# A change to a kernel

A Trainium2 kernel in Tile for eight cores. Each change is traced through the code before it is run; then its result is given, and at the end why.

## The reference

~~~python
import numpy as np
import jax
import jax.numpy as jnp
def _softmax(x, axis=-1):
    return jax.nn.softmax(x, axis=axis)
def _gelu(x):
    return jax.nn.gelu(x, approximate=True)
def _silu(x):
    return jax.nn.silu(x)
def _sigmoid(x):
    return jax.nn.sigmoid(x)
def _layernorm(x, axis=-1, eps=1e-05):
    m = jnp.mean(x, axis=axis, keepdims=True)
    v = jnp.var(x, axis=axis, keepdims=True)
    return (x - m) / jnp.sqrt(v + eps)
def _scatter_add(tgt, idx, src, axis=0):
    return tgt.at[idx].add(src)
def _segment_sum(src, seg, n):
    return jax.ops.segment_sum(src, seg, n)
kernel_name = 'mk_adaln_d1_jaxref_r8_377d10'
def setup_float32(seed: int=0):
    np.random.seed(seed)
    _w = jnp.asarray
    def _L0_attn_setup():
        import jax, jax.numpy as jnp
        import numpy as np
        B, T, C = (4, 512, 128)
        key = jax.random.key(0)
        x = jax.random.normal(key, (B, T, C), dtype=jnp.float32)
        return {'x': x}
    _L0_attn_in = _L0_attn_setup()
    def _L0_ffn_setup():
        import jax, jax.numpy as jnp
        import numpy as np
        B, SEQ, D, E, F = (4, 128, 128, 8, 512)
        CAPACITY = 2
        key = jax.random.key(0)
        ks = jax.random.split(key, 8)
        x = jax.random.normal(ks[0], (B, SEQ, D), jnp.float32)
        gate_weight = jax.random.normal(ks[1], (E, D), jnp.float32) * 0.006
        W1 = jax.random.normal(ks[2], (E, D, F), jnp.float32) * (1.0 / np.sqrt(D))
        b1 = jnp.zeros((E, F), jnp.float32)
        W2 = jax.random.normal(ks[3], (E, F, D), jnp.float32) * (1.0 / np.sqrt(F))
        b2 = jnp.zeros((E, D), jnp.float32)
        Ws1 = jax.random.normal(ks[4], (D, F), jnp.float32) * (1.0 / np.sqrt(D))
        bs1 = jnp.zeros((F,), jnp.float32)
        Ws2 = jax.random.normal(ks[5], (F, D), jnp.float32) * (1.0 / np.sqrt(F))
        bs2 = jnp.zeros((D,), jnp.float32)
        return {'x': x, 'gate_weight': gate_weight, 'W1': W1, 'b1': b1, 'W2': W2, 'b2': b2, 'Ws1': Ws1, 'bs1': bs1, 'Ws2': Ws2, 'bs2': bs2}
    _L0_ffn_in = _L0_ffn_setup()
    _L0_c = _w((lambda *s: np.random.randn(*s).astype(np.float32) * 0.05)(2, 128))
    _L0_wmod = _w((lambda *s: np.random.randn(*s).astype(np.float32) * 0.05)(128, 6 * 128) * 128 ** (-0.5))
    _d = {'L0_attn_x': _L0_attn_in['x'], 'L0_ffn_gate_weight': _L0_ffn_in['gate_weight'], 'L0_ffn_W1': _L0_ffn_in['W1'], 'L0_ffn_b1': _L0_ffn_in['b1'], 'L0_ffn_W2': _L0_ffn_in['W2'], 'L0_ffn_b2': _L0_ffn_in['b2'], 'L0_ffn_Ws1': _L0_ffn_in['Ws1'], 'L0_ffn_bs1': _L0_ffn_in['bs1'], 'L0_ffn_Ws2': _L0_ffn_in['Ws2'], 'L0_ffn_bs2': _L0_ffn_in['bs2'], 'L0_c': _L0_c, 'L0_wmod': _L0_wmod}
    _x0 = _d['L0_attn_x']
    _d['L0_attn_x'] = jax.random.normal(jax.random.fold_in(jax.random.key(0), 1), (2, 2048, 128), dtype=_x0.dtype)
    del _x0
    return _d
def reference_float32(L0_attn_x, L0_ffn_gate_weight, L0_ffn_W1, L0_ffn_b1, L0_ffn_W2, L0_ffn_b2, L0_ffn_Ws1, L0_ffn_bs1, L0_ffn_Ws2, L0_ffn_bs2, L0_c, L0_wmod):
    def _L0_attn_ref(x):
        import jax, jax.numpy as jnp
        import numpy as np
        B, T, C = (4, 512, 128)
        t = x.shape[1]
        tril = jnp.tril(jnp.ones((t, t), dtype=x.dtype))
        wei = jnp.where(tril == 0, -jnp.inf, jnp.zeros((t, t), dtype=x.dtype))
        wei = jax.nn.softmax(wei, axis=-1)
        out = jnp.einsum('ts,bsc->btc', wei, x)
        return out
    def _L0_ffn_ref(x, gate_weight, W1, b1, W2, b2, Ws1, bs1, Ws2, bs2):
        import jax, jax.numpy as jnp
        import numpy as np
        B, SEQ, D, E, F = (4, 128, 128, 8, 512)
        CAPACITY = 2
        Bb, s, Dd = x.shape
        Ee = gate_weight.shape[0]
        xf = x.reshape(-1, Dd)
        S = xf.shape[0]
        logits = xf @ gate_weight.T
        scores = jax.nn.softmax(logits, axis=-1).T
        k = S * CAPACITY
        vals, idx = jax.lax.top_k(scores.reshape(-1), k)
        eidx = idx // S
        tidx = idx % S
        gate = jnp.zeros((Ee, S), x.dtype).at[eidx, tidx].add(vals)
        h = jax.nn.gelu(jnp.einsum('sd,edf->esf', xf, W1) + b1[:, None, :], approximate=True)
        y = jnp.einsum('esf,efd->esd', h, W2) + b2[:, None, :]
        out = jnp.einsum('es,esd->sd', gate, y)
        shared = jax.nn.gelu(xf @ Ws1 + bs1, approximate=True) @ Ws2 + bs2
        out = out + shared
        return out.reshape(Bb, s, Dd)
    x = L0_attn_x
    mod = (_silu(L0_c) @ L0_wmod).reshape(L0_c.shape[0], 6, 1, -1)
    sa, ca, ga, sb, cb, gb = (mod[:, 0], mod[:, 1], mod[:, 2], mod[:, 3], mod[:, 4], mod[:, 5])
    ga = (2 * (ga >= 0) - 1) * jnp.maximum(jnp.abs(ga), 0.25)
    gb = (2 * (gb >= 0) - 1) * jnp.maximum(jnp.abs(gb), 0.25)
    h = _layernorm(x, axis=-1) * (1 + ca) + sa
    x = x + ga * _L0_attn_ref(h)
    h = _layernorm(x, axis=-1) * (1 + cb) + sb
    x = x + gb * _L0_ffn_ref(h, L0_ffn_gate_weight, L0_ffn_W1, L0_ffn_b1, L0_ffn_W2, L0_ffn_b2, L0_ffn_Ws1, L0_ffn_bs1, L0_ffn_Ws2, L0_ffn_bs2)
    return x
_drawn_inputs = setup_float32
def setup_float32(seed=0):
    import zlib
    import numpy as np
    out = dict(_drawn_inputs(seed))
    spreads = {'L0_ffn_b1': (0.0, 2.0),
     'L0_ffn_b2': (0.0, 0.8),
     'L0_ffn_bs1': (0.0, 0.515),
     'L0_ffn_bs2': (0.0, 0.34)}
    factors = {}
    for name, (base, spread) in spreads.items():
        noise = np.random.default_rng([zlib.crc32(name.encode()), seed]).standard_normal(out[name].shape)
        drawn = base * np.exp(spread * noise) if base else spread * noise
        out[name] = jnp.asarray(drawn.astype(out[name].dtype))
    for name, factor in factors.items():
        out[name] = (out[name] * factor).astype(out[name].dtype)
    return out
def setup_inputs():
    return {k: jnp.asarray(v).astype(jnp.bfloat16) for k, v in setup_float32(0).items()}
def reference(**inputs):
    out = reference_float32(**{k: v.astype(jnp.float32) for k, v in inputs.items()})
    return jax.tree.map(lambda v: v.astype(jnp.bfloat16), out)
~~~

## The kernel

This version passes the check below.

~~~python
import numpy as np
import ml_dtypes
from concourse import mybir
import concourse.bass as bass
AF = mybir.ActivationFunctionType
ALU = mybir.AluOpType
AX = mybir.AxisListType
F32 = mybir.dt.float32
BF = mybir.dt.bfloat16
I16 = mybir.dt.int16
T = 512
KTOP = 8192.0
D = 128
E = 8
ALPHA = 0.25
RG = [list(range(8))]
def input_shard_spec():
    return {
        "L0_attn_x": ("core_a", ("core_b", "hbm"), None),
        "L0_c": ("core_a", None),
    }
def _tables():
    bf = ml_dtypes.bfloat16
    p = np.arange(128)
    caus = np.zeros((8, 128, 8, 128), np.float32)
    pref = np.zeros((8, 33, 4, 128), np.float32)
    pref[:, 32] = 1.0
    for r in range(8):
        for j in range(4):
            inv = 1.0 / (512 * (r % 4) + 4 * p + j + 1.0)
            caus[r, :, j, :] = (p[:, None] <= p[None, :]) * inv[None, :]
            caus[r, :, 4 + j, :] = (p[:, None] < p[None, :]) * inv[None, :]
            for s in range(8):
                if s // 4 == r // 4 and s < r:
                    pref[r, s, j, :] = inv
    f32c = np.zeros((128, 196), np.float32)
    f32c[:, :128] = np.eye(128) - 1.0 / 128
    f32c[:, 128:160] = np.repeat(np.eye(32), 4, axis=0)
    f32c[:, 160:192] = np.repeat(np.arange(32)[:, None] > np.arange(32)[None, :], 4, axis=0)
    f32c[:, 192:196] = np.arange(128)[:, None] % 4 == np.arange(4)[None, :]
    cst = np.zeros((128, 520), np.uint16)
    cst[:, :392] = f32c.view(np.uint16)
    cst[:, 392:] = np.eye(128).astype(bf).view(np.uint16)
    return (caus.reshape(8, 128, 1024).astype(bf), pref.reshape(8, 33, 512).astype(bf), cst.view(bf))
def kernel(tc, ins, outs):
    nc = tc.nc
    ET = mybir.EngineType
    caus_np, pref_np, cst_np = _tables()
    caus_d = nc.inline_tensor(caus_np, "tab_caus")
    pref_d = nc.inline_tensor(pref_np, "tab_pref")
    cst_d = nc.inline_tensor(cst_np, "tab_cst")
    with tc.sbuf_pool(name="sb", bufs=1) as sb, tc.sbuf_pool(name="wk", bufs=4) as wk, \
            tc.psum_pool(name="psb", bufs=2) as psb, tc.psum_pool(name="psy", bufs=2) as psy, \
            tc.psum_pool(name="psa", bufs=1) as psa, tc.psum_pool(name="psm", bufs=1) as psm:
        slots = sb.tile([8, 128], BF, name="slots")
        hall = [sb.tile([128, 8, 32], F32, name=f"hall{k}") for k in range(2)]
        every = [sb.tile([128, 8, n * D], BF, name=f"every{k}") for k, n in enumerate((2, 2))]
        with tc.collective(replica_groups=RG, shared_outs=[t[:] for t in (slots, *hall, *every)], sems=6) as cc:
            with tc.manual_schedule(engines={ET.PE, ET.DVE, ET.Activation, ET.SP, ET.Pool}):
                _body(tc, cc, ins, outs, (caus_d, pref_d, cst_d), sb, wk, psb, psy, psa, psm, slots, hall, every)
class _Plan:
    LAT = {"PE": 0.2, "ACT": 0.15, "DVE": 0.13, "Pool": 0.15, "SP": 0.1}
    AHEAD = {"PE": 0.2, "ACT": 0.1, "DVE": 0.3, "Pool": 1.2, "SP": 0.0}
    def __init__(self):
        self.ops = {}
    def add(self, name, eng, dur, prio, fn, deps=(), t0=0.0, tail=0.0):
        assert name not in self.ops
        self.ops[name] = dict(eng=eng, dur=dur, prio=prio, fn=fn, deps=list(deps), t0=t0, tail=tail)
    def run(self):
        left, end, free, order = dict(self.ops), {}, {e: 0.0 for e in self.LAT}, []
        while left:
            best = None
            for eng in self.LAT:
                cand = []
                for n, o in left.items():
                    if o["eng"] == eng and all(d in end for d in o["deps"]):
                        r = o["t0"]
                        for d in o["deps"]:
                            p = self.ops[d]
                            same = p["eng"] == eng and eng in ("PE", "ACT", "Pool") and not p["tail"]
                            r = max(r, end[d] + p["tail"] + (0.0 if same else self.LAT[p["eng"]]))
                        cand.append((max(r, free[eng]), n, o))
                if not cand:
                    continue
                first = min(c[0] for c in cand)
                s, n, o = min((c for c in cand if c[0] <= first + (self.AHEAD[eng] if c[2]["prio"] < 0 else 0.0)),
                              key=lambda c: (c[2]["prio"], c[0]))
                if best is None or s < best[0]:
                    best = (s, n, o)
            s, n, o = best
            end[n] = s + o["dur"]
            free[o["eng"]] = end[n]
            order.append((s, len(order), n))
            del left[n]
        for s, _, n in sorted(order):
            self.ops[n]["fn"]()
        return order
def _after(tc, later, earlier):
    tc.add_manual_dep(later.ins, earlier.ins.name,
                      mybir.DependencyInfo(mybir.DependencyClass.Sync, mybir.DependencyReason.DATA),
                      reason="keep the DMA queues free for the exchange")
def _body(tc, cc, ins, outs, tabs, sb, wk, psb, psy, psa, psm, slots, hall, every):
    nc = tc.nc
    V, S, P, G = nc.vector, nc.scalar, nc.tensor, nc.gpsimd
    x, c, wmod = ins["L0_attn_x"], ins["L0_c"], ins["L0_wmod"]
    caus_d, pref_d, cst_d = tabs
    sem_x, sem_h0, sem_h1, *sem_o = cc.sems
    xt = sb.tile([128, 4, D], BF, name="xt")
    nc.sync.dma_start(out=xt[:], in_=x[0].rearrange("(p j) d -> p j d", j=4))
    cT = sb.tile([128, 1], BF, name="cT")
    nc.scalar.dma_start(out=cT[:], in_=c[:, :].rearrange("o d -> d o"))
    wm = sb.tile([128, 768], BF, name="wm")
    nc.sync.dma_start(out=wm[:], in_=wmod[:, :])
    b1 = sb.tile([128, 9, 512], BF, name="b1")
    b1v = lambda lo, hi: b1[:, lo:hi].rearrange("p e f -> p (e f)").bitcast(F32)
    G.memset(b1v(0, 5), 0.0)
    eps = sb.tile([128, 1], F32, name="eps")
    V.memset(eps[:], 1e-5)
    pre = sb.tile([128, 1], F32, name="pre")
    S.activation(out=pre[:], in_=eps[:], func=AF.Gelu_apprx_tanh)
    ones = sb.tile([128, 512], BF, name="ones")
    V.memset(ones[:], 1.0)
    V.memset(b1v(5, 9), 0.0)
    tiny = sb.tile([128, 1], F32, name="tiny")
    V.memset(tiny[:], 1e-30)
    mhalf = sb.tile([128, 2], F32, name="mhalf")
    V.memset(mhalf[:], -0.5)
    sg8 = sb.tile([33, 128], BF, name="sg8")
    V.memset(sg8[:], 0.0)
    gw = sb.tile([8, D], BF, name="gw")
    cst = sb.tile([128, 520], BF, name="cst")
    nc.sync.dma_start(out=cst[:], in_=cst_d[:, :])
    nc.sync.dma_start(out=gw[:], in_=ins["L0_ffn_gate_weight"][:, :])
    f32c = cst[:, 0:392].bitcast(F32)
    ident = cst[:, 392:520]
    NW = (2, 3, 4)
    w1 = [sb.tile([128, n, 512], BF, name=f"w1_{i}") for i, n in enumerate(NW)]
    w2 = [sb.tile([128, n, 4, D], BF, name=f"w2_{i}") for i, n in enumerate((1, 4, 4))]
    w1x = lambda e: w1[0][:, e] if e < 2 else (w1[1][:, e - 2] if e < 5 else w1[2][:, e - 5])
    w2x = lambda e: w2[0][:, 0] if e == 0 else w2[1 + (e - 1) // 4][:, (e - 1) % 4]
    nc.sync.dma_start(out=w1[0][:, 0, :], in_=ins["L0_ffn_Ws1"][:, :])
    nc.sync.dma_start(out=w1[0][:, 1, :], in_=ins["L0_ffn_W1"][0])
    pid = nc.sync.partition_id()
    caus = sb.tile([128, 1024], BF, name="caus")
    nc.sync.dma_start(out=caus[:], in_=caus_d[bass.ds(pid, 1), :, :].rearrange("o p f -> (o p) f"))
    pref = sb.tile([33, 512], BF, name="pref")
    nc.sync.dma_start(out=pref[:], in_=pref_d[bass.ds(pid, 1), :, :].rearrange("o p f -> (o p) f"))
    nc.sync.dma_start(out=w1[1][:], in_=ins["L0_ffn_W1"][1:4].rearrange("e d f -> d e f"))
    G.dma_start(out=b1[0:1, 0, :], in_=ins["L0_ffn_bs1"][:].unsqueeze(0))
    G.dma_start(out=b1[0:1, 1:9, :], in_=ins["L0_ffn_b1"][:, :].unsqueeze(0))
    iot = sb.tile([128, 32, 4], I16, name="iot")
    G.iota(iot[:], pattern=[[1, 32], [0, 4]], base=0, channel_multiplier=0)
    b2 = sb.tile([33, D], BF, name="b2")
    G.memset(b2[:], 0.0)
    gT = sb.tile([33, 4, 128], BF, name="gT")
    G.memset(gT[:].rearrange("p j t -> p (j t)").bitcast(F32), 0.0)
    G.memset(gT[32:33], 1.0)
    ones32 = sb.tile([128, 128], BF, name="ones32")
    V.memset(ones32[:], 1.0 / (128 * ALPHA))
    onesf = sb.tile([32, 128], F32, name="onesf")
    V.memset(onesf[:], 1.0)
    acc = psa.tile([128, 4, D], F32, name="acc")
    for _ in range(5):
        P.matmul(acc[:], ones[:, 0:128], ones[:], start=True, stop=True)
    st1 = sb.tile([128, 4, 6], F32, name="st1")
    mv1 = sb.tile([128, 4, 2], F32, name="mv1")
    rs1 = sb.tile([128, 2, 4], F32, name="rs1")
    th = sb.tile([128, 1], F32, name="th")
    hc = sb.tile([128, 1], F32, name="hc")
    sil = sb.tile([128, 1], F32, name="sil")
    parts = sb.tile([128, 3], BF, name="parts")
    S.activation(out=th[:], in_=cT[:], func=AF.Tanh, scale=0.5)
    V.bn_stats(out=st1[:, 0], in_=xt[:, 0])
    V.tensor_scalar(out=hc[:], in0=cT[:], scalar1=0.5, scalar2=None, op0=ALU.mult)
    V.scalar_tensor_tensor(out=sil[:], in0=th[:], scalar=1.0, in1=hc[:], op0=ALU.add, op1=ALU.mult)
    V.bn_stats(out=st1[:, 1], in_=xt[:, 1])
    V.tensor_copy(out=parts[:, 0:1], in_=sil[:])
    V.bn_stats(out=st1[:, 2], in_=xt[:, 2])
    V.tensor_tensor(out=parts[:, 1:2], in0=sil[:], in1=parts[:, 0:1], op=ALU.subtract)
    rem = sb.tile([128, 1], F32, name="rem")
    V.tensor_tensor(out=rem[:], in0=sil[:], in1=parts[:, 0:1], op=ALU.subtract)
    V.bn_stats(out=st1[:, 3], in_=xt[:, 3])
    V.tensor_tensor(out=parts[:, 2:3], in0=rem[:], in1=parts[:, 1:2], op=ALU.subtract)
    for j in range(4):
        V.bn_aggr(out=mv1[:, j], in_=st1[:, j])
    S.activation(out=rs1[:, 0], in_=mv1[:, :, 1], func=AF.Sqrt, bias=eps[:], scale=1.0)
    modp = psy.tile([128, 512], F32, name="modp", tag="y")
    for k in range(2):
        P.matmul(modp[:, 0:384], parts[:, k:k + 1].broadcast_to([128, 128]), wm[:, 0:384], start=k == 0, stop=False,
                 skip_group_check=True)
    P.matmul(modp[:, 256:384], parts[:, 2:3].broadcast_to([128, 128]), wm[:, 256:384], start=False, stop=True,
             skip_group_check=True)
    colp = psm.tile([128, 512], F32, name="colp", tag="m")
    for i, base in enumerate((384, 512)):
        for k in range(3):
            P.matmul(colp[:, i:i + 1], wm[:, base:base + 128], parts[:, k:k + 1], start=k == 0, stop=k == 2)
    for k in range(3):
        P.matmul(colp[:, 256:384], parts[:, k:k + 1].broadcast_to([128, 128]), wm[:, 640:768], start=k == 0, stop=k == 2)
    gtp = psy.tile([128, 8], BF, name="gtp", tag="y")
    P.transpose(gtp[:], gw[:], ident[0:8, 0:8])
    gtc = sb.tile([128, 8], F32, name="gtc")
    S.activation(out=gtc[:], in_=gtp[:], func=AF.Copy)
    P.matmul(acc[:], ident, xt[:], start=True, stop=False, skip_group_check=True)
    def busy(pool, tag, n):
        w = pool.tile([128, 512], F32, name="busy", tag=tag)
        for _ in range(n):
            P.matmul(w[:], ones[:, 0:128], ones[:], start=True, stop=True)
    def gain(bank, name, dt):
        g2 = bank[:, 256:384]
        ab = sb.tile([128, 128], F32, name=name + "a")
        S.activation(out=ab[:], in_=g2, func=AF.Abs)
        sg = sb.tile([128, 128], F32, name=name + "s")
        S.activation(out=sg[:], in_=g2, func=AF.Sign, bias=tiny[:])
        g = sb.tile([128, 128], dt, name=name)
        return g, lambda: V.scalar_tensor_tensor(out=g[:], in0=ab[:], scalar=0.25, in1=sg[:], op0=ALU.max, op1=ALU.mult)
    gab, fa = gain(modp, "ga", F32)
    cols = sb.tile([128, 2], F32, name="cols")
    V.reciprocal(out=rs1[:, 1], in_=rs1[:, 0])
    xn = sb.tile([128, 4, D], BF, name="xn")
    totp = psy.tile([128, 512], F32, name="totp", tag="y")
    for j in range(4):
        V.tensor_scalar(out=xn[:, j], in0=xt[:, j], scalar1=mv1[:, j, 0:1], scalar2=rs1[:, 1, j:j + 1],
                        op0=ALU.subtract, op1=ALU.mult)
        P.matmul(totp[0:1, 0:128], ones[:, 0:1], xn[:, j], start=j == 0, stop=j == 3)
        if j == 0:
            V.tensor_scalar(out=cols[:, 0:1], in0=colp[:, 0:1], scalar1=1.0 / (128 * ALPHA), scalar2=None, op0=ALU.mult)
            V.tensor_scalar(out=cols[:, 1:2], in0=colp[:, 1:2], scalar1=1.0, scalar2=None, op0=ALU.add)
            A16 = sb.tile([128, 128], BF, name="A16")
            A32 = sb.tile([128, 128], F32, name="A32")
            G.tensor_scalar(out=A32[:], in0=f32c[:, 0:128], scalar1=cols[:, 1:2], scalar2=cols[:, 0:1], op0=ALU.mult, op1=ALU.add)
            S.activation(out=A16[:], in_=f32c[:, 0:128], func=AF.Identity, scale=cols[:, 1:2], bias=cols[:, 0:1])
    gbb, fb = gain(colp, "gb", BF)
    fa()
    Gr = sb.tile([128, 128], BF, name="Gr")
    V.scalar_tensor_tensor(out=Gr[:], in0=modp[:, 128:256], scalar=1.0, in1=gab[:], op0=ALU.add, op1=ALU.mult)
    tot = sb.tile([1, 128], BF, name="tot")
    totc = V.tensor_copy(out=tot[:], in_=totp[0:1, 0:128])
    cc.remote_dma_broadcast_einops(slots[:], tot[:], remote_sem=sem_x, repeat="R p f -> S (R p) f")
    xg = sb.tile([128, 4, D], BF, name="xg")
    for i in (0, 2):
        V.tensor_tensor(out=xg[:, i:i + 2], in0=xn[:, i:i + 2], in1=Gr[:].unsqueeze(1).broadcast_to([128, 2, 128]), op=ALU.mult)
    V.tensor_tensor(out=sg8[32:33], in0=modp[32:33, 0:128], in1=gab[32:33], op=ALU.mult)
    S.activation(out=pre[:], in_=eps[:], func=AF.Gelu_apprx_tanh)
    late = [nc.sync.dma_start(out=w1[2][:], in_=ins["L0_ffn_W1"][4:8].rearrange("e d f -> d e f")),
            nc.sync.dma_start(out=w2[0][:, 0], in_=ins["L0_ffn_Ws2"][:, :].rearrange("(p c) d -> p c d", c=4)),
            nc.sync.dma_start(out=w2[1][:], in_=ins["L0_ffn_W2"][0:4].rearrange("e (p c) d -> p e c d", c=4)),
            nc.sync.dma_start(out=b2[0:8], in_=ins["L0_ffn_b2"][:, :]),
            nc.sync.dma_start(out=b2[32:33], in_=ins["L0_ffn_bs2"][:].unsqueeze(0)),
            nc.sync.dma_start(out=w2[2][:], in_=ins["L0_ffn_W2"][4:8].rearrange("e (p c) d -> p e c d", c=4))]
    for d in late:
        _after(tc, d, totc)
    w1t = sb.tile([128, 9, 512], BF, name="w1t")
    def transform(e0, n=1, between=lambda: None):
        wp = psb.tile([128, 2, 512], F32, name="wp", tag="big")
        for i in range(n):
            if i:
                between()
            P.matmul(wp[:, i], A16[:], w1x(e0 + i), start=True, stop=False)
            P.matmul(wp[:, i], ones32[:], b1[:, e0 + i], start=False, stop=True)
        return lambda: S.activation(out=w1t[:, e0:e0 + n], in_=wp[:, 0:n], func=AF.Copy)
    transform(0, 2)()
    for i in range(4):
        for j in range(4):
            m = j if i <= j else 4 + j
            P.matmul(acc[:, j], caus[:, m * 128:(m + 1) * 128], xg[:, i], start=False, stop=False, skip_group_check=True)
    gwh = sb.tile([128, 2, 8], BF, name="gwh")
    fb()
    cc.wait_inc(sem_x, 16, acquire=[slots[:]])
    V.tensor_tensor(out=sg8[0:8], in0=slots[:], in1=Gr[0:8], op=ALU.mult)
    for j in range(4):
        P.matmul(acc[:, j], pref[:, j * 128:(j + 1) * 128], sg8[:], start=False, stop=True, skip_group_check=True)
    transform(2, 2)()
    gwp = psm.tile([128, 8], F32, name="gwp", tag="m")
    P.matmul(gwp[:], A32[:], gtc[:], start=True, stop=True)
    transform(4, 2)()
    st2 = sb.tile([128, 4, 6], F32, name="st2")
    mv2 = sb.tile([128, 4, 2], F32, name="mv2")
    rs2 = sb.tile([128, 2, 4], F32, name="rs2")
    z = sb.tile([128, 4, D], BF, name="z")
    zT = sb.tile([128, 4, 128], BF, name="zT")
    zps = [psy.tile([128, 2, 128], BF, name="zp", tag="y") for _ in range(2)]
    for hf in (0, 2):
        for j in (hf, hf + 1):
            V.bn_stats(out=st2[:, j], in_=acc[:, j])
        for j in (hf, hf + 1):
            V.bn_aggr(out=mv2[:, j], in_=st2[:, j])
        V.tensor_scalar(out=rs2[:, 0, hf:hf + 2], in0=mv2[:, hf:hf + 2, 1], scalar1=1e-5, scalar2=None, op0=ALU.add)
        G.tensor_tensor(out=rs2[:, 1, hf:hf + 2], in0=rs2[:, 0, hf:hf + 2], in1=mhalf[:], op=ALU.pow)
    def zrow(j):
        V.tensor_scalar(out=z[:, j], in0=acc[:, j], scalar1=mv2[:, j, 0:1], scalar2=rs2[:, 1, j:j + 1],
                        op0=ALU.subtract, op1=ALU.mult)
    def turn(j):
        P.transpose(zps[j // 2][:, j % 2], z[:, j], ident)
    def lift(hf):
        V.tensor_scalar(out=zT[:, 2 * hf:2 * hf + 2], in0=zps[hf][:], scalar1=ALPHA, scalar2=None, op0=ALU.add)
    for j in range(4):
        zrow(j)
    turn(0)
    evac67 = transform(6, 2, between=lambda: [turn(j) for j in (1, 2, 3)])
    lift(0)
    V.tensor_copy(out=gwh[:, 0], in_=gwp[:])
    V.tensor_tensor(out=gwh[:, 1], in0=gwp[:], in1=gwh[:, 0], op=ALU.subtract)
    lift(1)
    evac67()
    w2g = sb.tile([128, 9, 4, D], BF, name="w2g")
    b2g = sb.tile([33, D], BF, name="b2g")
    plan = _Plan()
    add = plan.add
    zTf = zT[:].rearrange("p j t -> p (j t)")
    w1v = w1t[:].rearrange("d e (p c) -> d e c p", c=4)
    hp_, h_, yp_ = {}, {}, {}
    ys = sb.tile([128, 4, 4, D], BF, name="ys")
    accs = [sb.tile([128, D], F32, name=f"accs{j}") for j in range(4)]
    o = sb.tile([128, 4, D], BF, name="o")
    gate = sb.tile([128, 4, 8], F32, name="gate")
    gate16 = sb.tile([128, 4, 8], BF, name="gate16")
    units = [[(0, 0), (1, 0)], [(2, 0), (3, 0)]] + [[(0, e), (1, e)] for e in range(1, 9)]
    units += [[(j, e), (j, e + 1)] for j in (2, 3) for e in (1, 3, 5, 7)]
    bank = {2: 0, 3: 0, 4: 1, 5: 1, 6: 2, 7: 2, 8: 3, 9: 3, 10: 4, 11: 4, 12: 5, 13: 5, 14: 6, 15: 6, 16: 7, 17: 8}
    members = {b: [u for u in bank if bank[u] == b] for b in range(9)}
    KEPT = (0, 1, 2, 3)
    BY_POOL = ()
    def up(u, part):
        if part == 0:
            hp_[u] = psb.tile([128, 2, 4, 128], F32, name="hp2", tag="big")
        (j0, e0), (j1, e1) = units[u]
        if e0 == e1:
            for ch in (2 * part, 2 * part + 1):
                P.matmul(hp_[u][:].rearrange("p a c t -> p (a c t)")[:, ch * 256:ch * 256 + 256], w1v[:, e0, ch],
                         zTf[:, j0 * 128:j0 * 128 + 256], start=True, stop=True)
        else:
            for ch in range(4):
                P.matmul(hp_[u][:, part, ch], w1v[:, (e0, e1)[part], ch], zT[:, j0], start=True, stop=True)
    def act(u):
        h_[u] = wk.tile([128, 2, 4, 128], BF, name="h", tag="h")
        S.activation(out=h_[u][:], in_=hp_[u][:], func=AF.Gelu_apprx_tanh)
    def hidden(u, i, ch):
        if units[u][0][1] == units[u][1][1]:
            return h_[u][:].rearrange("p a c t -> p (a c t)")[:, ch * 256 + i * 128:ch * 256 + i * 128 + 128]
        return h_[u][:, i, ch]
    def down(u, i):
        j, e = units[u][i]
        if e == 0:
            for ch in range(4):
                P.matmul(acc[:, j], hidden(u, i, ch), w2g[:, 0, ch], start=False, stop=True, skip_group_check=True)
            return
        b = bank[u]
        if b not in yp_:
            yp_[b] = (psm if b == 6 else psy).tile([128, 4, 128], F32, name="yp", tag="m" if b == 6 else "y")
        n = members[b].index(u) * 2 + i
        for ch in range(4):
            P.matmul(yp_[b][:, n], hidden(u, i, ch), w2g[:, e, ch], start=ch == 0, stop=ch == 3)
    def gated(j, e, src, first, last):
        if first:
            V.tensor_scalar(out=accs[j][:], in0=src, scalar1=gate[:, j, e - 1:e], scalar2=None, op0=ALU.mult)
        else:
            V.scalar_tensor_tensor(out=o[:, j] if last else accs[j][:], in0=src, scalar=gate[:, j, e - 1:e],
                                   in1=accs[j][:], op0=ALU.mult, op1=ALU.add)
    def residual(j):
        V.tensor_tensor(out=accs[j][:], in0=accs[j][:], in1=acc[:, j], op=ALU.add)
    def pool_gate(b):
        g = gate[:, 0:2, 2 * b:2 * b + 2].rearrange("p j e -> p e j").unsqueeze(3).broadcast_to([128, 2, 2, 128])
        v = ys[:, b].rearrange("p (e j) d -> p e j d", e=2)
        G.tensor_tensor(out=v, in0=v, in1=g, op=ALU.mult)
    def pool_add(b):
        for i in range(2):
            P.matmul(acc[:, 0:2], ident, ys[:, b, 2 * i:2 * i + 2], start=False, stop=True, skip_group_check=True)
    def keep(b, i):
        V.tensor_copy(out=ys[:, b, 2 * i:2 * i + 2], in_=yp_[b][:, 2 * i:2 * i + 2])
    def fold(e, eng):
        eng.tensor_tensor(out=w2g[:, e], in0=w2x(e), in1=gbb[:].unsqueeze(1).broadcast_to([128, 4, 128]), op=ALU.mult)
    def foldb():
        G.tensor_tensor(out=b2g[:], in0=b2[:], in1=gbb[0:33], op=ALU.mult)
    def share(k):
        j0, n = ((0, 2), (2, 1), (3, 1))[k]
        e = (every[0][:], every[1][:, :, 0:128], every[1][:, :, 128:256])[k]
        cc.remote_dma_broadcast_einops(e, o[:, j0:j0 + n].rearrange("p j d -> p (j d)"), remote_sem=sem_o[k],
                                       repeat="R p f -> S p R f")
    def store(k):
        for i in ((0,), (1, 2))[k]:
            cc.wait_inc(sem_o[i], 16, acquire=[every[k][:]])
        dst = outs[0][:, :, :].flatten_outer_dims().rearrange("(r p j) d -> p r (j d)", r=8, j=4)
        nc.sync.dma_start(out=dst[:, :, k * 256:k * 256 + 256], in_=every[k][:])
    lgp = psm.tile([128, 4, 8], F32, name="lgp", tag="m")
    for j in range(4):
        P.matmul(lgp[:, j], zT[:, j], gwh[:, 0], start=True, stop=False)
        P.matmul(lgp[:, j], zT[:, j], gwh[:, 1], start=False, stop=True)
    mx = sb.tile([128, 4], F32, name="mx")
    sh = sb.tile([128, 4, 8], F32, name="sh")
    tnh = sb.tile([128, 4, 8], F32, name="tnh")
    den = sb.tile([128, 4, 8], F32, name="den")
    ex = sb.tile([128, 4, 8], F32, name="ex")
    sm = sb.tile([128, 2, 4], F32, name="sm")
    sc = sb.tile([128, 4, 8], F32, name="sc")
    bc = lambda ap: ap.unsqueeze(2).broadcast_to([128, 4, 8])
    spread = lambda a: a[:].rearrange("p (g c) -> p g c", c=4).unsqueeze(2).broadcast_to([128, 8, 32, 4])
    iota4 = iot[:].unsqueeze(1).broadcast_to([128, 8, 32, 4])
    last = [None]
    def chain(name, eng, dur, fn, tail=0.0):
        add(name, eng, dur, -1, fn, [last[0]] if last[0] else [], tail=tail, t0=0.1)
        last[0] = name
    chain("mx", "DVE", 0.1, lambda: V.tensor_reduce(out=mx[:], in_=lgp[:], axis=AX.X, op=ALU.max))
    chain("sh", "DVE", 0.1, lambda: V.tensor_tensor(out=sh[:], in0=lgp[:], in1=bc(mx[:]), op=ALU.subtract))
    chain("tnh", "ACT", 0.12, lambda: S.activation(out=tnh[:], in_=sh[:], func=AF.Tanh, scale=0.5))
    chain("den", "DVE", 0.09, lambda: V.tensor_scalar(out=den[:], in0=tnh[:], scalar1=-1.0, scalar2=1.0, op0=ALU.mult,
                                                      op1=ALU.add))
    chain("rden", "DVE", 0.27, lambda: V.reciprocal(out=den[:], in_=den[:]))
    chain("ex", "DVE", 0.1, lambda: V.scalar_tensor_tensor(out=ex[:], in0=tnh[:], scalar=1.0, in1=den[:], op0=ALU.add,
                                                           op1=ALU.mult))
    chain("sum", "DVE", 0.1, lambda: V.reduce_sum(out=sm[:, 0], in_=ex[:], axis=AX.X))
    chain("rsum", "DVE", 0.1, lambda: V.reciprocal(out=sm[:, 1], in_=sm[:, 0]))
    u64 = sb.tile([128, 4, 8], F32, name="u64")
    uf = u64[:].rearrange("p j e -> p (j e)")
    chain("u64", "DVE", 0.1, lambda: V.scalar_tensor_tensor(out=u64[:], in0=ex[:], scalar=64.0, in1=bc(sm[:, 1]), op0=ALU.mult,
                                                            op1=ALU.mult))
    small = lambda n, dt: sb.tile([128, 32], dt, name=n)
    a0, b0, a1, b1d, a1s = (small(n, I16) for n in ("a0", "b0", "a1", "b1d", "a1s"))
    f0, f1, f2, hi, w_ = (small(n, F32) for n in ("f0", "f1", "f2", "hi", "w_"))
    hot = [sb.tile([128, 8, 32, 4], BF, name=f"hot{k}") for k in range(4)]
    c32 = sb.tile([128, 1], F32, name="c32")
    c1 = sb.tile([128, 1], F32, name="c1")
    thr = sb.tile([128, 1], F32, name="thr")
    off = lambda name, dur, fn, dep: add(name, "DVE", dur, 0.5, fn, dep)
    sts = V.scalar_tensor_tensor
    chain("a0", "DVE", 0.09, lambda: V.tensor_scalar(out=a0[:], in0=uf, scalar1=-0.5, scalar2=31.0, op0=ALU.add, op1=ALU.min))
    chain("f0", "DVE", 0.1, lambda: V.tensor_tensor(out=f0[:], in0=uf, in1=a0[:], op=ALU.subtract))
    chain("hot0", "DVE", 0.6, lambda: V.tensor_tensor(out=hot[0][:], in0=spread(a0), in1=iota4, op=ALU.is_equal))
    chain("b0", "DVE", 0.09, lambda: V.tensor_scalar(out=b0[:], in0=f0[:], scalar1=32.0, scalar2=-0.5, op0=ALU.mult, op1=ALU.add))
    chain("hot1", "DVE", 0.6, lambda: V.tensor_tensor(out=hot[1][:], in0=spread(b0), in1=iota4, op=ALU.is_ge))
    off("f1", 0.1, lambda: sts(out=f1[:], in0=f0[:], scalar=32.0, in1=b0[:], op0=ALU.mult, op1=ALU.subtract), ["hot1"])
    off("hi", 0.1, lambda: sts(out=hi[:], in0=a0[:], scalar=32.0, in1=b0[:], op0=ALU.mult, op1=ALU.add), ["hot1"])
    off("a1", 0.09, lambda: V.tensor_scalar(out=a1[:], in0=f1[:], scalar1=31.0, scalar2=-0.5, op0=ALU.mult, op1=ALU.add), ["f1"])
    off("f2", 0.1, lambda: sts(out=f2[:], in0=f1[:], scalar=31.0, in1=a1[:], op0=ALU.mult, op1=ALU.subtract), ["a1"])
    off("w_", 0.1, lambda: sts(out=w_[:], in0=hi[:], scalar=32.0, in1=a1[:], op0=ALU.mult, op1=ALU.add), ["a1", "hi"])
    off("b1d", 0.09, lambda: V.tensor_scalar(out=b1d[:], in0=f2[:], scalar1=32.0, scalar2=-0.5, op0=ALU.mult, op1=ALU.add),
        ["f2"])
    off("hot3", 0.6, lambda: V.tensor_tensor(out=hot[3][:], in0=spread(b1d), in1=iota4, op=ALU.is_ge), ["b1d"])
    off("sc", 0.09, lambda: V.tensor_scalar(out=sc[:], in0=u64[:], scalar1=1.0 / 64, scalar2=None, op0=ALU.mult), ["hot1"])
    def rank(k, more=()):
        diag = sb.tile([128, 32, 4], F32, name=f"diag{k}")
        hist = sb.tile([128, 32], F32, name=f"hist{k}")
        hs = sb.tile([128, 32], F32, name=f"hs{k}")
        ge = sb.tile([32, 32], F32, name=f"ge{k}")
        na = sb.tile([32, 1], F32, name=f"na{k}")
        ps = {}
        sem = (sem_h0, sem_h1)[k]
        def count():
            ps["h"] = psm.tile([128, 32, 4], F32, name="hp", tag="m")
            for i in range(8):
                P.matmul(ps["h"][:], hot[2 * k][:, i], hot[2 * k + 1][:, i], start=i == 0, stop=i == 7)
        def cumul():
            ps["c"] = psm.tile([32, 32], F32, name="cp", tag="m")
            P.matmul(ps["c"][:], f32c[:, 128:160], hs[:], start=True, stop=False)
            P.matmul(ps["c"][:], f32c[:, 160:192], hs[:, 0:1].broadcast_to([128, 32]), start=False, stop=True)
        def cell():
            ps["n"] = psm.tile([128, 1], F32, name="np_", tag="m")
            P.matmul(ps["n"][:], onesf[:], na[:], start=True, stop=True)
        def send():
            cc.remote_dma_broadcast_einops(hall[k][:], hist[:], remote_sem=sem, repeat="R p f -> S p R f")
            cc.wait_inc(sem, 16, acquire=[hall[k][:]])
        chain(f"count{k}", "PE", 0.53, count)
        plan.ops[f"count{k}"]["deps"] += list(more)
        chain(f"diag{k}", "DVE", 0.2, lambda: V.tensor_tensor(
            out=diag[:], in0=ps["h"][:], in1=f32c[:, 192:196].unsqueeze(1).broadcast_to([128, 32, 4]), op=ALU.mult))
        chain(f"hist{k}", "DVE", 0.2, lambda: V.reduce_sum(out=hist[:], in_=diag[:], axis=AX.X))
        chain(f"send{k}", "Pool", 0.1, send, tail=0.8)
        chain(f"hs{k}", "DVE", 0.34, lambda: V.reduce_sum(out=hs[:], in_=hall[k][:].rearrange("a s b -> a b s"), axis=AX.X))
        chain(f"cumul{k}", "PE", 0.24, cumul)
        chain(f"ge{k}", "DVE", 0.1, lambda: V.tensor_scalar(out=ge[:], in0=ps["c"][:], scalar1=KTOP, scalar2=None,
                                                            op0=ALU.is_ge, op1=ALU.add, accum_out=na[:]))
        chain(f"cell{k}", "PE", 0.24, cell)
        return ps
    ps0 = rank(0)
    chain("c32", "DVE", 0.07, lambda: V.tensor_scalar(out=c32[:], in0=ps0["n"][:], scalar1=-1.0, scalar2=32.0, op0=ALU.add,
                                                      op1=ALU.mult))
    chain("a1s", "DVE", 0.15, lambda: V.tensor_scalar(out=a1s[:], in0=w_[:], scalar1=c32[:], scalar2=31.0, op0=ALU.subtract,
                                                      op1=ALU.min))
    chain("hot2", "DVE", 0.6, lambda: V.tensor_tensor(out=hot[2][:], in0=spread(a1s), in1=iota4, op=ALU.is_equal))
    plan.ops["a1s"]["deps"].append("w_")
    ps1 = rank(1, ["hot3"])
    off("c1", 0.07, lambda: V.tensor_scalar(out=c1[:], in0=c32[:], scalar1=1.0 / 1024, scalar2=-1.0 / (32 * 992), op0=ALU.mult,
                                            op1=ALU.add), ["c32"])
    chain("thr", "DVE", 0.07, lambda: V.tensor_scalar(out=thr[:], in0=ps1["n"][:], scalar1=1.0 / (32 * 992), scalar2=c1[:],
                                                      op0=ALU.mult, op1=ALU.add))
    plan.ops["thr"]["deps"] += ["c1", "sc"]
    chain("gate", "DVE", 0.16, lambda: sts(out=gate[:], in0=u64[:], scalar=thr[:], in1=sc[:], op0=ALU.is_ge, op1=ALU.mult))
    chain("gate16", "DVE", 0.09, lambda: V.tensor_copy(out=gate16[:], in_=gate[:]))
    gTp_ = {}
    def gturn():
        gTp_[0] = psm.tile([8, 4, 128], BF, name="gTp", tag="m")
        for j in range(4):
            P.transpose(gTp_[0][:, j], gate16[:, j], ident)
    def bias_e():
        for j in range(4):
            P.matmul(acc[:, j], gT[:, j], b2g[:], start=False, stop=True, skip_group_check=True)
    chain("gturn", "PE", 0.3, gturn)
    chain("gTc", "DVE", 0.33, lambda: V.tensor_copy(out=gT[0:8], in_=gTp_[0][:]))
    chain("bias_e", "PE", 0.3, bias_e)
    arrive = lambda e: 0.0
    for e in range(9):
        by_v = e in (2, 4)
        add(f"fold{e}", "DVE" if by_v else "Pool", 0.335 if by_v else 1.107, e, lambda e=e, n=V if by_v else G: fold(e, n),
            t0=arrive(e))
        if e == 4:
            add("foldb", "Pool", 0.38, 4.5, foldb)
    big = []
    for u in range(18):
        if u == 6:
            ev = {}
            add("tr8", "PE", 0.53, u - 0.5, lambda ev=ev: ev.update(f=transform(8)), big[-2:-1])
            add("ev8", "ACT", 0.48, u - 0.5, lambda ev=ev: ev["f"](), ["tr8"])
            big.append("ev8")
        for part in range(2):
            add(f"up{u}{part}", "PE", 0.262, u, lambda u=u, part=part: up(u, part),
                [f"up{u}0"] if part else big[-2:-1] + (["ev8"] if max(e for _, e in units[u]) == 8 else []))
        add(f"act{u}", "ACT", 0.904, u, lambda u=u: act(u), [f"up{u}1"])
        big.append(f"act{u}")
        for i in range(2):
            j, e = units[u][i]
            dep = [f"act{u}", f"fold{e}"] + ([f"down{u}0"] if i else [])
            b = bank.get(u)
            if b is not None and b >= 2:
                dep += ["gTc"] if b == 6 else [f"free{b - (2 if b < 6 else 3)}"]
            add(f"down{u}{i}", "PE", 0.265, u + 2.5, lambda u=u, i=i: down(u, i), dep)
    left = {j: [] for j in range(4)}
    pooled = []
    for b in range(9):
        us = members[b]
        done = [f"down{u}1" for u in us]
        if b in KEPT:
            for i in range(2):
                add(f"keep{b}{i}", "DVE", 0.33, 1, lambda b=b, i=i: keep(b, i), done)
            add(f"free{b}", "DVE", 0.0, 1, lambda: None, [f"keep{b}0", f"keep{b}1"])
            if b in BY_POOL:
                add(f"pg{b}", "Pool", 1.0, 20 + b, lambda b=b: pool_gate(b), [f"free{b}", "gate"])
                add(f"pa{b}", "PE", 0.27, 7, lambda b=b: pool_add(b), [f"pg{b}"])
                pooled.append(f"pa{b}")
                continue
        for m, u in enumerate(us):
            for i in range(2):
                j, e = units[u][i]
                left[j].append((e, b, 2 * m + i, [f"free{b}"] if b in KEPT else done))
        if b not in KEPT:
            add(f"free{b}", "DVE", 0.0, 2 + b, lambda: None, [f"g{j}_{e}" for u in us for j, e in units[u]])
    prev = {}
    for j, row in left.items():
        for n, (e, b, pos, dep) in enumerate(row):
            src = ys[:, b, pos] if b in KEPT else None
            if n == len(row) - 3:
                add(f"res{j}", "DVE", 0.23, 2.5 + b, lambda j=j: residual(j),
                    [prev[j], "bias_e", "down01" if j < 2 else "down11"] + (pooled if j < 2 else []))
                prev[j] = f"res{j}"
            add(f"g{j}_{e}", "DVE", 0.263, 2 + b, lambda j=j, e=e, b=b, pos=pos, n=n, k=len(row): gated(
                j, e, ys[:, b, pos] if b in KEPT else yp_[b][:, pos], n == 0, n == k - 1),
                dep + (["gate"] if n == 0 else [prev[j]]))
            prev[j] = f"g{j}_{e}"
    for k, js in enumerate(((0, 1), (2,), (3,))):
        add(f"share{k}", "Pool", 0.1, -1, lambda k=k: share(k), [prev[j] for j in js])
    add("store0", "SP", 0.1, 0, lambda: store(0), ["share0"])
    add("store1", "SP", 0.1, 0, lambda: store(1), ["share1", "share2"])
    plan.run()
~~~

## The check

Each version is built for the chip and then run in the instruction-level simulator with its race detector on. The run must end, and the outputs must be finite and agree with the reference within bounds. A version can fail by a data race, a semaphore race, a deadlock, NaN or inf, wrong values, a read of memory that it has not written, or a refusal by the build. The simulator fills memory that was never written with NaN and refuses most reads of bytes that still belong to an earlier tile. Tile gives a tile its slot at its first write; tiles of one tag take their slots in the order in which the code first writes them, while other ready work may be reordered; a deadlock over slots is found when the kernel is built. The race detector takes semaphore waits and drains, with what follows from them, as order. Queue order serves between TensorE's matmuls and transposes, except in the row-tile case below; on another engine it does not order a compute instruction's write after an earlier compute instruction's read, whatever the distance. It also counts as data races, when nothing orders them, two engines on one PSUM bank and 32-partition quadrant, reads included; two matmuls from different row tiles of one tiling mode into one bank and quadrant; and two Pool instructions in which different Q7 cores both read or both write the same 16 partitions, the cores being counted from each operand's start partition. A wait on an engine's compute instruction covers its earlier compute instructions. Most reads of SBUF or PSUM bytes last written under another tensor's name are refused, padding included.

## Change 1, to the kernel above

~~~diff
--- before.py
+++ after.py
@@ -319,7 +319,7 @@
     bank = {2: 0, 3: 0, 4: 1, 5: 1, 6: 2, 7: 2, 8: 3, 9: 3, 10: 4, 11: 4, 12: 5, 13: 5, 14: 6, 15: 6, 16: 7, 17: 8}
     members = {b: [u for u in bank if bank[u] == b] for b in range(9)}
     KEPT = (0, 1, 2, 3)
-    BY_POOL = ()
+    BY_POOL = (0, 1, 2)
     def up(u, part):
         if part == 0:
             hp_[u] = psb.tile([128, 2, 4, 128], F32, name="hp2", tag="big")
~~~

### Trace

1. The diff has one hunk: `BY_POOL = ()` becomes `(0, 1, 2)`. For banks 0, 1 and 2 the plan now takes the `if b in BY_POOL:` arm. That arm adds `pg{b}` on Pool (in place on `ys[:, b]`, reading `gate`) and `pa{b}` on PE (into the `acc` bank), appends to `pooled`, and skips by `continue` the entries for `left[j]`. No pool tag, semaphore or shape is declared anew.

2. Which outputs sit in banks 0 to 2? `units[2..9]` are `[(0, e), (1, e)]` for e = 1..8, and `bank` gives units 2,3 to bank 0, units 4,5 to bank 1, 6,7 to bank 2 and 8,9 to bank 3. So bank b < 4 holds experts 2b+1 and 2b+2 for j = 0 and 1. In `down`, `n = members[b].index(u) * 2 + i` gives positions (e first, j0), (e first, j1), (e second, j0), (e second, j1).

3. Does `pool_gate` pair values with the right gates? It takes `gate[:, 0:2, 2 * b:2 * b + 2]` rearranged to "p e j". Elsewhere the gate column is `e - 1`, which is 2b and 2b+1 for this bank. `v` is `"p (e j) d -> p e j d"` with e=2, matching step 2. For b = 0 the columns are 0,1; for b = 2 they are 4,5, experts 5 and 6. The pairing is right.

4. Are its operands legal? `ys`, `gate` and the output are all SBUF; the Trainium skill's PSUM page bars GpSimd from PSUM only, and none is used. Out and in0 are the identical access pattern, so each element is read and then replaced at its own place. Partitions 0-127 map to the same cores in each instruction. All bytes of `ys[:, b]` come from `keep{b}0` and `keep{b}1`, which `free{b}` waits for. Closed by `[f"free{b}", "gate"]`.

5. Does `pool_add` add the right pairs? For i = 0 it adds `ys[:, b, 0:2]` to `acc[:, 0:2]`, that is (j0, j1) of the first expert; i = 1 adds the second. N is 256, within the bank. `start=False` accumulates on columns that the earlier group already wrote. The lhsT is `ident`, bf16. So after pa0, pa1 and pa2, `acc[:, 0:2]` holds residual, shared expert and experts 1 to 6, gated.

6. Who then reads `acc[:, 0:2]`? Only `residual(j)`, through `res{j}`. That op is added when `n == len(row) - 3`. Counting the rows: formerly `left[0]` had two entries from each of banks 0..3, 8 in all, so n = 5 matched. Now banks 0, 1 and 2 leave by `continue`, and only bank 3 appends: units 8 and 9, e = 7 and 8. So `left[0]` has 2 entries and `left[1]` has 2. Then `len(row) - 3` is -1, while n runs over 0 and 1. Does any n match? None does, so `res0` and `res1` are never added.

7. What does the row then write? For j = 0, n = 0: `first` is true, `accs[0] = ys[:, 3, 0] * gate[:, 0, 6]`. n = 1: `last` is `n == k - 1`, 1 == 1, so `o[:, 0] = ys[:, 3, 2] * gate[:, 0, 7] + accs[0]`. The same holds for j = 1. `o[:, 0:2]` therefore lacks x, the attention term, the shared expert, the biases and experts 1 to 6. `share0` sends these bytes, and `store(0)` writes them as columns 0..255 of each group of four rows: half of the output.

8. For j = 2 and 3, banks 4..8 still give rows of 8 entries, n = 5 matches, and `"down11"` and `"bias_e"` stand as dependencies. Their results stand.

9. Could something fail earlier? The plan's names: `prev[j]` exists for j = 0 after `g0_7`, and `share0` depends on `g0_8` and `g1_8`, so no KeyError arises. `pa{b}` has no successor, but it is scheduled since `run` empties `left`. Slots: the `keep`/`free` chain for tag "y" is untouched; bank 2 still needs `free0`, bank 3 `free1`. Pool order: `pg` depends on `gate`, which follows `send1`, so a topological order places it after both exchange waits; no cycle. PE writes to `acc` beside DVE's `res2`/`res3` are ordered by Tile's same-bank tracking of the tile.

10. NaN: `o[:, 0:2]` is fully written from written `ys` and `gate`, so the missing term leaves finite values. No unwritten byte is read.

11. Forecast: the build and run should end normally, since the new Pool and PE work is sound in itself. The certain fault is step 6: with rows of two entries the test `len(row) - 3` never holds, so `residual(0)` and `residual(1)` vanish and half the output lacks x and nearly everything else. That is far outside any bound on every schedule: finite wrong values.

Verdict before the run: it gives wrong values (chance of passing: 2 in 100).

### Result

The version gave wrong values.

~~~text
AssertionError: relative error 7.076708e-01 > 2e-2
assert 0.7076708287815406 < 0.02
~~~

## Trying a fix

Step 6 of the trace found this fault: in rows of two entries `n == len(row) - 3` never holds, so `res0` and `res1` vanish. Half the output lacking its main terms accounts for the message's 7.076708e-01 against 2e-2. The slot must be clamped to 1, the earliest after `accs[j]` is written.

~~~diff
--- before.py
+++ after.py
@@ -547,5 +547,5 @@
         for n, (e, b, pos, dep) in enumerate(row):
             src = ys[:, b, pos] if b in KEPT else None
-            if n == len(row) - 3:
+            if n == max(1, len(row) - 3):
                 add(f"res{j}", "DVE", 0.23, 2.5 + b, lambda j=j: residual(j),
                     [prev[j], "bias_e", "down01" if j < 2 else "down11"] + (pooled if j < 2 else []))
~~~

Rows 0 and 1 now place `res{j}` at n = 1, after `g{j}_7` wrote `accs[j]` and before `g{j}_8` writes `o`; it waits for `bias_e`, `down01` and all three `pa` entries. Rows 2 and 3 keep n = 5. New exposure: the Pool product with a four-dimensional broadcast is now actually checked, and the gated values are rounded to bf16 once more, small beside 2e-2. No slot or semaphore is added. Chance of passing: 90 in 100.

The patched version passed the check.

The run confirms that `res0` and `res1` back in the plan bring the values within bounds, with all three pooled banks kept; the patched version was not run on a chip. The patch cures the fault and gives up no part of the change. The clamp needs at least two entries in a row: with bank 3 pooled too, rows 0 and 1 would be empty and `prev[j]` for `share0` would raise a KeyError (not run).

## Why change 1 failed

The rule comes from the code: `residual(j)` is what carries `acc[:, j]` into `o`, and the plan holds it only if some n in the row meets the trigger. The trigger counts back from the end of a list that `BY_POOL` shortens. In the original kernel `BY_POOL` was empty, and rows of eight entries protected it: n = 5.

A chip would be harmed too: the instructions are never emitted, so it would store the same incomplete sums (not run).

The trace in hindsight. The forecast was right, and steps 6 and 7 decided it. The failing run ended and reported a finite error, which settles the doubts weighed in steps 9 and 10 over a KeyError, a slot cycle, a race on `acc` and NaN. The patched version also bears out steps 3 and 5: the pooled products now reach the output through `residual`, and their values pass. Step 9's order between PE and DVE on `acc` rests on Tile's tracking, not on a printed wait.

To carry over. When a setting moves items out of a list that a later loop walks, recount the list and test any step triggered by an index such as `len(row) - 3` against every n; a trigger that no n meets drops the step silently.
